# A change to a kernel

A Trainium2 kernel in Tile for eight cores. Each change is traced through the code before it is run; then its result is given, and at the end why.

## The kernel

This version passes the check below.

~~~python
import math
import concourse.bass as bass
import concourse.tile as tile
from concourse import mybir
F32 = mybir.dt.float32
BF16 = mybir.dt.bfloat16
F16 = mybir.dt.float16
U32 = mybir.dt.uint32
ALU = mybir.AluOpType
ACT = mybir.ActivationFunctionType
AX = mybir.AxisListType
LNEXP = "natural_log_exp_and_others"
SILU = "silu_and_others"
def input_shard_spec():
    return {"L0_attn_x": (("core_a", "core_b", "hbm"), None, None)}
def kernel(tc, ins, outs):
    nc = tc.nc
    V, S, G, T, SP = nc.vector, nc.scalar, nc.gpsimd, nc.tensor, nc.sync
    with (
        tc.tile_pool(name="sb", bufs=1) as sb,
        tc.tile_pool(name="hp", bufs=4) as hp,
        tc.tile_pool(name="wk", bufs=2) as wk,
        tc.tile_pool(name="ps", bufs=1, space=bass.MemoryType.PSUM) as ps,
        tc.manual_schedule(engines={mybir.EngineType.Activation, mybir.EngineType.SP}),
    ):
        def st(shape, dt, name):
            return sb.tile(shape, dt, name=name)
        def big():
            return ps.tile([128, 4, 256], F32, name="psA", tag="A", bufs=2)
        def mid(shape=(128, 2, 256), dt=F32):
            return ps.tile(list(shape), dt, name="psB", tag="B", bufs=2)
        def row(n):
            return ins[n].rearrange("(o i) -> o i", o=1)
        xb = st([128, 2, 128], BF16, "xb")
        SP.dma_start(out=xb[:], in_=ins["L0_attn_x"][0].rearrange("(p j) d -> p j d", j=2))
        S.preload_act_table_set(LNEXP)
        w1raw = st([128, 9, 512], BF16, "w1raw")
        w2 = st([128, 9, 512], BF16, "w2")
        wr1 = st([128, 32], BF16, "wr1")
        def load_w1(a, b):
            SP.dma_start(out=w1raw[:, a:b, :], in_=ins["L0_ffn_We1"][a:b].rearrange("e d i -> d e i"))
        def load_w2(a, b):
            SP.dma_start(out=w2[:, a:b, :], in_=ins["L0_ffn_We2"][a:b].rearrange("e (p c) n -> p e (c n)", c=4))
        load_w1(0, 1)
        SP.dma_start(out=wr1[:], in_=ins["L0_ffn_Wr1"][:, :])
        load_w1(1, 3)
        load_w2(0, 2)
        load_w1(3, 5)
        load_w2(2, 4)
        load_w1(5, 7)
        load_w2(4, 6)
        load_w1(7, 8)
        SP.dma_start(out=w1raw[:, 8, :], in_=ins["L0_ffn_Ws1"][:, :])
        load_w2(6, 8)
        SP.dma_start(out=w2[:, 8, :], in_=ins["L0_ffn_Ws2"].rearrange("(p c) n -> p (c n)", c=4))
        vecs = st([8, 128], BF16, "vecs")
        w_in = st([128, 256], BF16, "w_in")
        SP.dma_start(out=w_in[:], in_=ins["L0_attn_W_in"][:, :])
        cwb = st([128, 3, 128], BF16, "cwb")
        SP.dma_start(out=cwb[:], in_=ins["L0_attn_conv_w"].rearrange("k o d -> (o k) d").partition_broadcast(128))
        for i, n in enumerate(("L0_attn_gamma", "L0_attn_beta", "L0_attn_conv_b", "L0_attn_b_dt", "L0_attn_A",
                               "L0_attn_D_skip", "L1_ffn_mu_r", "L1_ffn_mu_k")):
            SP.dma_start(out=vecs[i:i + 1, :], in_=row(n))
        wcat = st([128, 112], BF16, "wcat")
        SP.dma_start(out=wcat[:, 0:64], in_=ins["L0_attn_W_xp"][:, :])
        SP.dma_start(out=wcat[:, 64:80], in_=ins["L0_attn_W_Bg"][:, :])
        SP.dma_start(out=wcat[:, 96:112], in_=ins["L0_attn_W_Cg"][:, :])
        wup = st([112, 128], BF16, "wup")
        SP.dma_start(out=wup[0:64, :], in_=ins["L0_attn_W_dt"][:, :])
        SP.dma_start(out=wup[64:80, :], in_=ins["L0_attn_W_Bp"][:, :])
        SP.dma_start(out=wup[96:112, :], in_=ins["L0_attn_W_Cp"][:, :])
        w_out = st([128, 128], BF16, "w_out")
        SP.dma_start(out=w_out[:], in_=ins["L0_attn_W_out"][:, :])
        lw = st([128, 5, 128], BF16, "lw")
        for i, n in enumerate(("L1_ffn_W_r", "L1_ffn_W_k", "L1_ffn_W_v", "L1_attn_Wv", "L1_attn_Wo")):
            SP.dma_start(out=lw[:, i, :], in_=ins[n][:, :])
        spl = st([64, 128], BF16, "spl")
        SP.dma_start(out=spl[:], in_=ins["L1_attn_splat_positions"][:, :])
        vec2 = st([2, 64], BF16, "vec2")
        SP.dma_start(out=vec2[0:1, :], in_=row("L1_attn_splat_log_scales"))
        SP.dma_start(out=vec2[1:2, :], in_=row("L1_attn_splat_amplitudes"))
        idf = st([128, 128], F32, "idf")
        G.memset(idf[:], 0.0)
        G.affine_select(out=idf[:], in_=idf[:], compare_op=ALU.not_equal, fill=1.0, base=0,
                        pattern=[[-1, 128]], channel_multiplier=1)
        idh = st([128, 128], F16, "idh")
        V.tensor_copy(idh[:], idf[:])
        trk = st([128, 128], BF16, "trk")
        V.tensor_scalar(trk[:], idf[:], idf[:, 127:128], None, ALU.subtract)
        idb = st([128, 128], BF16, "idb")
        V.tensor_copy(idb[:], idf[:])
        xnT_F = [st([128, 256], F16, f"xnTF{i}") for i in range(2)]
        rh = [st([33, 256], F32, f"rh{i}") for i in range(2)]
        G.memset(xnT_F[0][:], 1.0)
        G.memset(rh[0][:], 1.0)
        NB = 2
        b1c = st([128, NB, 4], F32, "b1c")
        G.dma_start(out=b1c[:], in_=ins["L0_ffn_be1"][0:NB].rearrange("e (p c) -> p e c", c=4))
        br1 = st([32, 1], F32, "br1")
        G.dma_start(out=br1[:], in_=ins["L0_ffn_br1"].rearrange("(i o) -> i o", o=1))
        wr2 = st([33, 8], F32, "wr2")
        G.dma_start(out=wr2[0:32, :], in_=ins["L0_ffn_Wr2"][:, :])
        G.dma_start(out=wr2[32:33, :], in_=row("L0_ffn_br2"))
        w1 = st([128, 9, 512], F16, "w1")
        G.dma_start(out=w1[127:128, 0:8, :], in_=ins["L0_ffn_be1"].rearrange("(o e) i -> o e i", o=1))
        G.dma_start(out=w1[127:128, 8, :], in_=row("L0_ffn_bs1"))
        b2 = st([9, 128], F16, "b2")
        G.dma_start(out=b2[0:8, :], in_=ins["L0_ffn_be2"][:, :])
        G.dma_start(out=b2[8:9, :], in_=row("L0_ffn_bs2"))
        iota8 = st([128, 8], F32, "iota8")
        for e in range(8):
            G.memset(iota8[:, e:e + 1], float(e))
        ec = st([128, 2, 8], F32, "ec")
        G.memset(ec[:], math.e)
        ech = st([128, 2], F32, "ech")
        G.memset(ech[:], math.exp(0.5))
        b2d = st([9, 128], F16, "b2d")
        G.tensor_scalar(b2d[:], b2[:], 2.0, 0.0, ALU.mult, ALU.add)
        G.memset(xnT_F[1][:], 1.0)
        G.memset(rh[1][:], 1.0)
        ones = st([128, 128], F32, "ones")
        G.memset(ones[:], 1.0)
        onesh = st([128, 64], F16, "onesh")
        G.memset(onesh[:], 1.0)
        def stats(x, name):
            mv = st([128, 2, 2], F32, name + "mv")
            for j in range(2):
                bs = wk.tile([128, 6], F32, name="bs", tag="bs")
                V.bn_stats(bs[:], x[:, j, :])
                V.bn_aggr(mv[:, j, :], bs[:])
            return mv
        eps1 = st([128, 2], F32, "eps1")
        V.memset(eps1[:, 0:1], 1e-5)
        V.memset(eps1[:, 1:2], 1e-10)
        def rstd_of(mv, name, a=1.0, which=0):
            r = st([128, 2], F32, name + "rs")
            S.activation(r[:], mv[:, :, 1], ACT.Ln, bias=eps1[:, which:which + 1], scale=a)
            S.activation(r[:], r[:], ACT.Exp, scale=-0.5)
            return r
        def normalize(x, mv, r, dt, name):
            xn = st([128, 2, 128], dt, name + "xn")
            for j in range(2):
                V.tensor_scalar(xn[:, j, :], x[:, j, :], mv[:, j, 0:1], r[:, j:j + 1], ALU.subtract, ALU.mult)
            return xn
        def transpose2(xn, dt):
            ident = idh if dt == F16 else idf
            p = mid((128, 2, 128), dt)
            for j in range(2):
                T.transpose(p[:, j, :], xn[:, j, :], ident[:])
            return p
        def tview(ap):
            return ap.rearrange("q (p j) -> q j p", j=2)
        def derive_w1(e):
            p = mid((128, 512))
            T.matmul(p[:], trk[:], w1raw[:, e, :], start=True, stop=True)
            V.tensor_copy(w1[0:127, e, :], p[0:127, :])
        def moe(x, idx, first):
            nm = f"F{idx}"
            mv = stats(x, nm)
            r = rstd_of(mv, nm)
            S.preload_act_table_set(SILU)
            xn = normalize(x, mv, r, F16, nm)
            p = transpose2(xn, F16)
            pf = p[:].rearrange("q j t -> q (j t)")
            xnT = xnT_F[idx]
            xnP = st([128, 256], F16, nm + "xnP")
            V.tensor_copy(xnP[:], pf)
            V.tensor_copy(xnT[0:127, :], pf[0:127])
            pr = mid((32, 256))
            T.matmul(pr[:], wr1[:], xnP[:], start=True, stop=True)
            V.tensor_scalar(rh[idx][0:32, :], pr[:], br1[:], 0.0, ALU.add, ALU.max)
            pl = mid((128, 2, 8))
            for j in range(2):
                T.matmul(pl[:, j, :], rh[idx][:, j * 128:(j + 1) * 128], wr2[:], start=True, stop=True)
            lg = st([128, 2, 8], F32, nm + "lg")
            V.tensor_copy(lg[:], pl[:])
            m8 = st([128, 2, 8], F32, nm + "m8")
            i8 = st([128, 2, 8], U32, nm + "i8")
            for j in range(2):
                V.max(m8[:, j, :], lg[:, j, :])
            dd = st([128, 2, 8], F32, nm + "dd")
            V.tensor_tensor(dd[:], m8[:], m8[:, :, 0:1].broadcast_to([128, 2, 8]), ALU.subtract)
            ex = st([128, 2, 8], F32, nm + "ex")
            G.tensor_tensor(ex[:], ec[:], dd[:], ALU.pow)
            for j in range(2):
                V.max_index(i8[:, j, :], m8[:, j, :], lg[:, j, :])
            i8f = st([128, 2, 2], F32, nm + "i8f")
            V.tensor_copy(i8f[:], i8[:, :, 0:2])
            sm = st([128, 2], F32, nm + "sm")
            V.reduce_sum(sm[:], ex[:], axis=AX.X)
            V.reciprocal(sm[:], sm[:])
            q = st([128, 2], F32, nm + "q")
            V.scalar_tensor_tensor(q[:], ex[:, :, 1], 1.0, sm[:], ALU.subtract, ALU.mult)
            G.tensor_tensor(q[:], ech[:], q[:], ALU.pow)
            wsel = st([128, 2, 2], F32, nm + "wsel")
            V.tensor_scalar(wsel[:, 0, :], q[:], 1.0, 2.0, ALU.add, ALU.mult)
            V.reciprocal(wsel[:, 0, :], wsel[:, 0, :])
            V.tensor_scalar(wsel[:, 1, :], wsel[:, 0, :], -1.0, 0.5, ALU.mult, ALU.add)
            wg = st([128, 2, 9], F32, nm + "wg")
            wg2 = st([128, 2, 8], F32, nm + "wg2")
            G.memset(wg[:, :, 8:9], 0.5)
            for j in range(2):
                G.tensor_scalar(wg[:, j, 0:8], iota8[:], i8f[:, j, 0:1], wsel[:, 0, j:j + 1], ALU.is_equal, ALU.mult)
                G.tensor_scalar(wg2[:, j, :], iota8[:], i8f[:, j, 1:2], wsel[:, 1, j:j + 1], ALU.is_equal, ALU.mult)
            G.tensor_tensor(wg[:, :, 0:8], wg[:, :, 0:8], wg2[:], ALU.add)
            acc = st([128, 2, 128], F32, nm + "acc")
            wgT = st([9, 2, 128], F16, nm + "wgT")
            for e in range(9):
                cols = first and e < NB
                if first and not cols:
                    derive_w1(e)
                pa = big()
                for c in range(4):
                    lw_ = (w1raw if cols else w1)[:, e, :].rearrange("q (p c) -> q c p", c=4)[:, c, :]
                    T.matmul(pa[:, c, :], lw_, (xnP if cols else xnT)[:], start=True, stop=True)
                h = hp.tile([128, 4, 256], F16, name="h", tag="h")
                if cols:
                    for c in range(4):
                        S.activation(h[:, c, :], pa[:, c, :], ACT.Silu, bias=b1c[:, e, c:c + 1])
                else:
                    S.activation(h[:], pa[:], ACT.Silu)
                py = ps.tile([128, 2, 128], F32, name="psY", tag="Y", bufs=2)
                if e == 8:
                    pw = mid((9, 2, 128))
                    for j in range(2):
                        T.transpose(pw[:, j, :], wg[:, j, :], idf[:])
                    V.tensor_copy(wgT[:], pw[:])
                for j in range(2):
                    if e == 8:
                        T.matmul(py[:, j, :], wgT[:, j, :], b2d[:], start=True, stop=False)
                    for c in range(4):
                        T.matmul(py[:, j, :], h[:, c, j * 128:(j + 1) * 128], w2[:, e, c * 128:(c + 1) * 128],
                                 start=(c == 0 and e < 8), stop=(c == 3))
                for j in range(2):
                    V.scalar_tensor_tensor(acc[:, j, :], py[:, j, :], 0.5 if e == 8 else wg[:, j, e:e + 1],
                                           (x if e == 0 else acc)[:, j, :], ALU.mult, ALU.add)
            S.preload_act_table_set(LNEXP)
            return acc
        x1 = moe(xb, 0, True)
        pv = mid((128, 16), BF16)
        T.transpose(pv[:, 0:8], vecs[0:8, :], idb[0:8, 0:8])
        vt = st([128, 8], F32, "vt")
        V.tensor_copy(vt[:], pv[:, 0:8])
        gamma, beta, convb, bdt, Acol, Dcol, mur, muk = [vt[:, i:i + 1] for i in range(8)]
        winf = st([128, 128], F32, "winf")
        G.tensor_copy(winf[:], w_in[:, 128:256])
        wconv = st([128, 3, 128], F32, "wconv")
        for k in range(3):
            G.tensor_tensor(wconv[:, k, :], w_in[:, 0:128], cwb[:, k, :], ALU.mult)
        woutf = st([128, 128], F32, "woutf")
        G.tensor_copy(woutf[:], w_out[:])
        pc = mid((112, 128), BF16)
        T.transpose(pc[0:80, :], wcat[:, 0:80], idb[:])
        T.transpose(pc[96:112, :], wcat[:, 96:112], idb[:])
        wcatT = st([112, 128], BF16, "wcatT")
        V.tensor_copy(wcatT[0:80, :], pc[0:80, :])
        V.tensor_copy(wcatT[96:112, :], pc[96:112, :])
        wdbc = st([128, 3, 128], F32, "wdbc")
        for i, (a, b) in enumerate(((0, 64), (64, 80), (96, 112))):
            pm = mid((128, 128))
            T.matmul(pm[:], wcatT[a:b, :], wup[a:b, :], start=True, stop=True)
            V.tensor_copy(wdbc[:, i, :], pm[:])
        xT = st([128, 258], F32, "AxT")
        G.memset(xT[:, 0:1], 0.0)
        G.memset(xT[:, 257:258], 0.0)
        mv = stats(x1, "A")
        r2 = rstd_of(mv, "A2", 1.0 + 1e-5, 1)
        r = rstd_of(mv, "A")
        S.preload_act_table_set(SILU)
        xn = normalize(x1, mv, r2, F32, "A")
        p = transpose2(xn, F32)
        V.tensor_scalar(tview(xT[:, 1:257]), p[:], gamma, beta, ALU.mult, ALU.add)
        px = mid((128, 256))
        for k in range(3):
            T.matmul(px[:], wconv[:, k, :], xT[:, k:k + 256], start=(k == 0), stop=(k == 2))
        pz = mid((128, 256))
        T.matmul(pz[:], winf[:], xT[:, 1:257], start=True, stop=True)
        xa = st([128, 256], F32, "xa")
        S.activation(xa[:], px[:], ACT.Silu, bias=convb)
        sz = st([128, 256], F32, "sz")
        S.activation(sz[:], pz[:], ACT.Silu)
        S.preload_act_table_set(LNEXP)
        pd = big()
        for i in range(3):
            T.matmul(pd[:, i, :], wdbc[:, i, :], xa[:], start=True, stop=True)
        ab = st([128, 256], F32, "ab")
        V.tensor_scalar(ab[:], pd[:, 0, :], bdt, 40.0, ALU.add, ALU.min)
        S.activation(ab[:], ab[:], ACT.Exp)
        S.activation(ab[:], ab[:], ACT.Ln, bias=1.0)
        dl = st([128, 256], F32, "dl")
        V.scalar_tensor_tensor(dl[:], pd[:, 0, :], bdt, ab[:], ALU.add, ALU.max)
        dA = st([128, 256], F32, "dA")
        S.activation(dA[:], dl[:], ACT.Exp, scale=Acol)
        u = st([128, 256], F32, "u")
        V.tensor_tensor(u[:], pd[:, 1, :], xa[:], ALU.mult)
        V.tensor_tensor(u[:], u[:], dl[:], ALU.mult)
        hs = st([128, 256], F32, "hs")
        V.tensor_tensor_scan(hs[:], dA[:], u[:], 0.0, ALU.mult, ALU.add)
        cs = st([128, 256], F32, "cs")
        V.tensor_tensor(cs[:], pd[:, 2, :], sz[:], ALU.mult)
        xd = st([128, 256], F32, "xd")
        V.scalar_tensor_tensor(xd[:], xa[:], Dcol, sz[:], ALU.mult, ALU.mult)
        base = st([128, 2, 128], F32, "Abase")
        for j in range(2):
            V.tensor_scalar(base[:, j, :], x1[:, j, :], mv[:, j, 0:1], r[:, j:j + 1], ALU.subtract, ALU.mult)
        G.tensor_tensor(base[:], base[:], x1[:], ALU.add)
        V.tensor_tensor(hs[:], hs[:], cs[:], ALU.mult)
        po = mid((128, 2, 128))
        for j in range(2):
            T.matmul(po[:, j, :], tview(xd[:])[:, j, :], woutf[:], start=True, stop=False)
            T.matmul(po[:, j, :], tview(hs[:])[:, j, :], woutf[:], start=False, stop=True)
        x2 = st([128, 2, 128], F32, "x2")
        V.tensor_tensor(x2[:], base[:], po[:], ALU.add)
        for e in range(NB):
            derive_w1(e)
        x3 = moe(x2, 1, False)
        mu1 = st([128, 2], F32, "mu1")
        V.tensor_scalar(mu1[:], vt[:, 6:8], -1.0, 1.0, ALU.mult, ALU.add)
        pv2 = mid((64, 2), BF16)
        T.transpose(pv2[:], vec2[:], idb[0:2, 0:2])
        la = st([64, 2], F32, "la")
        V.tensor_copy(la[:], pv2[:])
        lwT = st([128, 4, 128], BF16, "lwT")
        for i in range(4):
            pt = mid((128, 128), BF16)
            T.transpose(pt[:], lw[:, i, :], idb[:])
            V.tensor_copy(lwT[:, i, :], pt[:])
        wr_f = st([128, 2, 128], F32, "wr_f")
        G.tensor_scalar(wr_f[:, 0, :], lwT[:, 0, :], mur, None, ALU.mult)
        G.tensor_scalar(wr_f[:, 1, :], lwT[:, 0, :], mu1[:, 0:1], None, ALU.mult)
        wr_h = st([128, 2, 128], F16, "wr_h")
        G.tensor_copy(wr_h[:], wr_f[:])
        wk_h = st([128, 2, 128], F16, "wk_h")
        G.tensor_scalar(wk_h[:, 0, :], lwT[:, 1, :], muk, None, ALU.mult)
        G.tensor_scalar(wk_h[:, 1, :], lwT[:, 1, :], mu1[:, 1:2], None, ALU.mult)
        wv_q = st([128, 128], BF16, "wv_q")
        G.tensor_scalar(wv_q[:], lwT[:, 2, :], 0.25, None, ALU.mult)
        pm = mid((128, 128))
        T.matmul(pm[:], lwT[:, 3, :], lw[:, 4, :], start=True, stop=True)
        wvo = st([128, 128], F16, "wvo")
        V.tensor_copy(wvo[:], pm[:])
        pp = mid((128, 64), BF16)
        T.transpose(pp[:], spl[:], idb[0:64, 0:64])
        pm2 = st([128, 64], F16, "pm2")
        V.tensor_scalar(pm2[:], pp[:], -2.0, None, ALU.mult)
        pT = st([128, 64], F32, "pT")
        V.tensor_copy(pT[:], pp[:])
        pT2 = st([128, 64], F32, "pT2")
        G.tensor_tensor(pT2[:], pT[:], pT[:], ALU.mult)
        spf = st([64, 128], F32, "spf")
        p2c = st([64, 1], F32, "p2c")
        G.tensor_tensor(spf[:], spl[:], spl[:], ALU.mult)
        V.reduce_sum(p2c[:], spf[:], axis=AX.X)
        a2 = st([64, 1], F32, "a2")
        V.tensor_tensor(a2[:], la[:, 1:2], la[:, 1:2], ALU.mult)
        qc = st([64, 1], F32, "qc")
        S.activation(qc[:], la[:, 0:1], ACT.Exp, scale=-2.0)
        V.tensor_scalar(qc[:], qc[:], -0.5, None, ALU.mult)
        pq = mid((128, 64))
        qd = st([64, 64], F32, "qd")
        V.tensor_scalar(qd[:], idf[0:64, 0:64], qc[:], None, ALU.mult)
        T.matmul(pq[:], ones[0:64, :], qd[:], start=True, stop=True)
        qb = st([128, 64], F32, "qb")
        V.tensor_copy(qb[:], pq[:])
        def cmix(x, nm, fine, out_dt):
            mv = stats(x, nm)
            r = rstd_of(mv, nm)
            S.preload_act_table_set(SILU)
            dt = F32 if fine else F16
            xn = normalize(x, mv, r, dt, nm)
            p = transpose2(xn, dt)
            xh = st([128, 257], F16, nm + "xh")
            G.memset(xh[:, 0:1], 0.0)
            V.tensor_copy(tview(xh[:, 1:257]), p[:])
            if fine:
                xt = st([128, 257], F32, nm + "xt")
                G.memset(xt[:, 0:1], 0.0)
                S.copy(tview(xt[:, 1:257]), p[:])
                wr = wr_f
            else:
                xt, wr = xh, wr_h
            pk = mid((128, 256))
            T.matmul(pk[:], wk_h[:, 0, :], xh[:, 1:257], start=True, stop=False)
            T.matmul(pk[:], wk_h[:, 1, :], xh[:, 0:256], start=False, stop=True)
            pr = mid((128, 2, 128))
            for j in range(2):
                T.matmul(pr[:, j, :], tview(xt[:, 1:257])[:, j, :], wr[:, 0, :], start=True, stop=False)
                T.matmul(pr[:, j, :], tview(xt[:, 0:256])[:, j, :], wr[:, 1, :], start=False, stop=True)
            rk = st([128, 256], F32, nm + "rk")
            S.activation(rk[:], pk[:], ACT.Relu)
            ka = st([128, 256], F16, nm + "ka")
            V.tensor_tensor(ka[:], pk[:], rk[:], ALU.mult)
            pv = mid((128, 2, 128))
            for j in range(2):
                T.matmul(pv[:, j, :], tview(ka[:])[:, j, :], wv_q[:], start=True, stop=True)
            th = st([128, 2, 128], F32, nm + "th")
            S.activation(th[:], pr[:], ACT.Tanh, scale=0.5)
            V.scalar_tensor_tensor(th[:], th[:], 1.0, pv[:], ALU.add, ALU.mult)
            y = st([128, 2, 128], out_dt, nm + "y")
            V.tensor_tensor(y[:], th[:], x[:], ALU.add)
            return y
        x4 = cmix(x3, "K", True, F32)
        S.preload_act_table_set(LNEXP)
        mv = stats(x4, "Gs")
        r = rstd_of(mv, "Gs")
        xn = normalize(x4, mv, r, F16, "Gs")
        p = transpose2(xn, F16)
        pf = p[:].rearrange("q j t -> q (j t)")
        xh = st([128, 256], F16, "Gxh")
        V.tensor_copy(xh[:], pf)
        xq = st([128, 256], F16, "Gxq")
        S.activation(xq[:], pf, ACT.Square)
        pg = mid((128, 2, 64))
        for j in range(2):
            T.matmul(pg[:, j, :], xh[:, j * 128:(j + 1) * 128], pm2[:], start=True, stop=False)
            T.matmul(pg[:, j, :], xq[:, j * 128:(j + 1) * 128], onesh[:], start=False, stop=False)
            T.matmul(pg[:, j, :], ones[:], pT2[:], start=False, stop=True)
        pgT = mid((64, 256))
        T.matmul(pgT[:], pm2[:], xh[:], start=True, stop=False)
        T.matmul(pgT[:], onesh[:], xq[:], start=False, stop=True)
        pvv = ps.tile([128, 2, 128], F32, name="psY", tag="Y", bufs=2)
        for j in range(2):
            T.matmul(pvv[:, j, :], xh[:, j * 128:(j + 1) * 128], wvo[:], start=True, stop=True)
        v1 = st([128, 2, 129], BF16, "v1")
        G.memset(v1[:, :, 128:129], 1.0)
        S.copy(v1[:, :, 0:128], pvv[:])
        ga = st([128, 2, 64], F32, "ga")
        for j in range(2):
            V.scalar_tensor_tensor(ga[:, j, :], pg[:, j, :], 0.0, qb[:], ALU.max, ALU.mult)
        ge = st([128, 2, 64], BF16, "ge")
        S.activation(ge[:], ga[:], ACT.Exp)
        gaT = st([64, 256], F32, "gaT")
        V.tensor_scalar(gaT[:], pgT[:], p2c[:], 0.0, ALU.add, ALU.max)
        geT = st([64, 256], BF16, "geT")
        S.activation(geT[:], gaT[:], ACT.Exp, scale=qc[:])
        pM = mid((64, 129))
        for j in range(2):
            T.matmul(pM[:], ge[:, j, :], v1[:, j, :], start=(j == 0), stop=(j == 1))
        Mb = st([64, 129], BF16, "Mb")
        V.tensor_scalar(Mb[:], pM[:], a2[:], None, ALU.mult)
        pO = mid((128, 2, 129))
        for j in range(2):
            T.matmul(pO[:, j, :], geT[:, j * 128:(j + 1) * 128], Mb[:], start=True, stop=True)
        rd = st([128, 2], F32, "rd")
        V.tensor_scalar(rd[:], pO[:, :, 128], 1e-8, None, ALU.add)
        V.reciprocal(rd[:], rd[:])
        x5 = st([128, 2, 128], F32, "x5")
        for j in range(2):
            V.scalar_tensor_tensor(x5[:, j, :], pO[:, j, 0:128], rd[:, j:j + 1], x4[:, j, :], ALU.mult, ALU.add)
        y = cmix(x5, "L", False, BF16)
        every = st([128, 8, 256], BF16, "every")
        with tc.collective(replica_groups=[list(range(8))], shared_outs=[every[:]], sems=1) as cc:
            (recv,) = cc.sems
            cc.remote_dma_broadcast_einops(every[:], y[:].rearrange("p j d -> p (j d)"), remote_sem=recv,
                                           repeat="R p f -> S p R f")
            cc.wait_inc(recv, 16, acquire=[every[:]])
        SP.dma_start(out=outs[0].rearrange("r (p j) d -> p r (j d)", j=2), in_=every[:])
~~~

## The check

Each version is built for the chip and then run in the instruction-level simulator with its race detector on. The run must end, and the outputs must be finite and agree with the reference within bounds. A version can fail by a data race, a semaphore race, a deadlock, NaN or inf, wrong values, a read of memory that it has not written, or a refusal by the build. The simulator fills memory that was never written with NaN and refuses most reads of bytes that still belong to an earlier tile. Tile gives a tile its slot at its first write; tiles of one tag take their slots in the order in which the code first writes them, while other ready work may be reordered; a deadlock over slots is found when the kernel is built.

## Change 1, to the kernel above

~~~diff
--- before.py
+++ after.py
@@ -41,9 +41,17 @@
             SP.dma_start(out=w1raw[:, a:b, :], in_=ins["L0_ffn_We1"][a:b].rearrange("e d i -> d e i"))
         def load_w2(a, b):
             SP.dma_start(out=w2[:, a:b, :], in_=ins["L0_ffn_We2"][a:b].rearrange("e (p c) n -> p e (c n)", c=4))
+        NB = 2
+        b1r = st([128, NB, 4], BF16, "b1r")
+        br1 = st([32, 1], BF16, "br1")
+        wr2r = st([33, 8], BF16, "wr2r")
         load_w1(0, 1)
         SP.dma_start(out=wr1[:], in_=ins["L0_ffn_Wr1"][:, :])
+        SP.dma_start(out=b1r[:], in_=ins["L0_ffn_be1"][0:NB].rearrange("e (p c) -> p e c", c=4))
+        SP.dma_start(out=br1[:], in_=ins["L0_ffn_br1"].rearrange("(i o) -> i o", o=1))
         load_w1(1, 3)
+        SP.dma_start(out=wr2r[0:32, :], in_=ins["L0_ffn_Wr2"][:, :])
+        SP.dma_start(out=wr2r[32:33, :], in_=row("L0_ffn_br2"))
         load_w2(0, 2)
         load_w1(3, 5)
         load_w2(2, 4)
@@ -79,6 +87,13 @@
         vec2 = st([2, 64], BF16, "vec2")
         SP.dma_start(out=vec2[0:1, :], in_=row("L1_attn_splat_log_scales"))
         SP.dma_start(out=vec2[1:2, :], in_=row("L1_attn_splat_amplitudes"))
+        wz = st([128, 512], BF16, "wz")
+        V.memset(wz[:], 0.0)
+        def warm(n):
+            p = mid((128, 512))
+            for _ in range(n):
+                T.matmul(p[:], wz[:, 0:128], wz[:], start=True, stop=True)
+        warm(11)
         idf = st([128, 128], F32, "idf")
         G.memset(idf[:], 0.0)
         G.affine_select(out=idf[:], in_=idf[:], compare_op=ALU.not_equal, fill=1.0, base=0,
@@ -93,35 +108,25 @@
         rh = [st([33, 256], F32, f"rh{i}") for i in range(2)]
         G.memset(xnT_F[0][:], 1.0)
         G.memset(rh[0][:], 1.0)
-        NB = 2
-        b1c = st([128, NB, 4], F32, "b1c")
-        G.dma_start(out=b1c[:], in_=ins["L0_ffn_be1"][0:NB].rearrange("e (p c) -> p e c", c=4))
-        br1 = st([32, 1], F32, "br1")
-        G.dma_start(out=br1[:], in_=ins["L0_ffn_br1"].rearrange("(i o) -> i o", o=1))
-        wr2 = st([33, 8], F32, "wr2")
-        G.dma_start(out=wr2[0:32, :], in_=ins["L0_ffn_Wr2"][:, :])
-        G.dma_start(out=wr2[32:33, :], in_=row("L0_ffn_br2"))
         w1 = st([128, 9, 512], F16, "w1")
         G.dma_start(out=w1[127:128, 0:8, :], in_=ins["L0_ffn_be1"].rearrange("(o e) i -> o e i", o=1))
         G.dma_start(out=w1[127:128, 8, :], in_=row("L0_ffn_bs1"))
         b2 = st([9, 128], F16, "b2")
         G.dma_start(out=b2[0:8, :], in_=ins["L0_ffn_be2"][:, :])
         G.dma_start(out=b2[8:9, :], in_=row("L0_ffn_bs2"))
-        iota8 = st([128, 8], F32, "iota8")
+        iota = st([128, 2, 8], F32, "iota")
         for e in range(8):
-            G.memset(iota8[:, e:e + 1], float(e))
-        ec = st([128, 2, 8], F32, "ec")
-        G.memset(ec[:], math.e)
-        ech = st([128, 2], F32, "ech")
-        G.memset(ech[:], math.exp(0.5))
-        b2d = st([9, 128], F16, "b2d")
-        G.tensor_scalar(b2d[:], b2[:], 2.0, 0.0, ALU.mult, ALU.add)
+            G.memset(iota[:, :, e:e + 1], float(e))
         G.memset(xnT_F[1][:], 1.0)
         G.memset(rh[1][:], 1.0)
         ones = st([128, 128], F32, "ones")
         G.memset(ones[:], 1.0)
         onesh = st([128, 64], F16, "onesh")
         G.memset(onesh[:], 1.0)
+        b2d = st([9, 128], F16, "b2d")
+        G.tensor_scalar(b2d[:], b2[:], 2.0, 0.0, ALU.mult, ALU.add)
+        b1c = st([128, NB, 4], F32, "b1c")
+        wr2 = st([33, 8], F32, "wr2")
         def stats(x, name):
             mv = st([128, 2, 2], F32, name + "mv")
             for j in range(2):
@@ -168,6 +173,9 @@
             V.tensor_copy(xnT[0:127, :], pf[0:127])
             pr = mid((32, 256))
             T.matmul(pr[:], wr1[:], xnP[:], start=True, stop=True)
+            if first:
+                V.tensor_copy(wr2[:], wr2r[:])
+                V.tensor_copy(b1c[:], b1r[:])
             V.tensor_scalar(rh[idx][0:32, :], pr[:], br1[:], 0.0, ALU.add, ALU.max)
             pl = mid((128, 2, 8))
             for j in range(2):
@@ -181,28 +189,37 @@
             dd = st([128, 2, 8], F32, nm + "dd")
             V.tensor_tensor(dd[:], m8[:], m8[:, :, 0:1].broadcast_to([128, 2, 8]), ALU.subtract)
             ex = st([128, 2, 8], F32, nm + "ex")
-            G.tensor_tensor(ex[:], ec[:], dd[:], ALU.pow)
-            for j in range(2):
-                V.max_index(i8[:, j, :], m8[:, j, :], lg[:, j, :])
-            i8f = st([128, 2, 2], F32, nm + "i8f")
-            V.tensor_copy(i8f[:], i8[:, :, 0:2])
+            dn = st([128, 2, 8], F32, nm + "dn")
             sm = st([128, 2], F32, nm + "sm")
-            V.reduce_sum(sm[:], ex[:], axis=AX.X)
-            V.reciprocal(sm[:], sm[:])
             q = st([128, 2], F32, nm + "q")
-            V.scalar_tensor_tensor(q[:], ex[:, :, 1], 1.0, sm[:], ALU.subtract, ALU.mult)
-            G.tensor_tensor(q[:], ech[:], q[:], ALU.pow)
-            wsel = st([128, 2, 2], F32, nm + "wsel")
-            V.tensor_scalar(wsel[:, 0, :], q[:], 1.0, 2.0, ALU.add, ALU.mult)
-            V.reciprocal(wsel[:, 0, :], wsel[:, 0, :])
-            V.tensor_scalar(wsel[:, 1, :], wsel[:, 0, :], -1.0, 0.5, ALU.mult, ALU.add)
+            sel = st([128, 2, 2, 8], F32, nm + "sel")
+            sel2 = st([128, 2, 2, 8], F32, nm + "sel2")
             wg = st([128, 2, 9], F32, nm + "wg")
-            wg2 = st([128, 2, 8], F32, nm + "wg2")
             G.memset(wg[:, :, 8:9], 0.5)
-            for j in range(2):
-                G.tensor_scalar(wg[:, j, 0:8], iota8[:], i8f[:, j, 0:1], wsel[:, 0, j:j + 1], ALU.is_equal, ALU.mult)
-                G.tensor_scalar(wg2[:, j, :], iota8[:], i8f[:, j, 1:2], wsel[:, 1, j:j + 1], ALU.is_equal, ALU.mult)
-            G.tensor_tensor(wg[:, :, 0:8], wg[:, :, 0:8], wg2[:], ALU.add)
+            def gates_exp():
+                S.activation(ex[:], dd[:], ACT.Tanh, scale=0.5)
+                V.tensor_scalar(dn[:], ex[:], -1.0, 1.0, ALU.mult, ALU.add)
+                V.reciprocal(dn[:], dn[:])
+                V.scalar_tensor_tensor(ex[:], ex[:], 1.0, dn[:], ALU.add, ALU.mult)
+                V.reduce_sum(sm[:], ex[:], axis=AX.X)
+                V.reciprocal(sm[:], sm[:])
+                V.scalar_tensor_tensor(q[:], ex[:, :, 1], 1.0, sm[:], ALU.subtract, ALU.mult)
+            def gates_select():
+                for j in range(2):
+                    V.max_index(i8[:, j, :], m8[:, j, :], lg[:, j, :])
+                i8f = st([128, 2, 2], F32, nm + "i8f")
+                V.tensor_copy(i8f[:], i8[:, :, 0:2])
+                for k in range(2):
+                    V.tensor_tensor(sel[:, k, :, :], iota[:], i8f[:, :, k:k + 1].broadcast_to([128, 2, 8]),
+                                    ALU.is_equal)
+                V.tensor_tensor(sel2[:, 0, :, :], sel[:, 0, :, :], sel[:, 1, :, :], ALU.add)
+                V.tensor_tensor(sel2[:, 1, :, :], sel[:, 0, :, :], sel[:, 1, :, :], ALU.subtract)
+                V.tensor_scalar(sel2[:], sel2[:], 0.25, None, ALU.mult)
+            def gates_final():
+                S.activation(q[:], q[:], ACT.Tanh, scale=-0.25)
+                for j in range(2):
+                    V.scalar_tensor_tensor(wg[:, j, 0:8], sel2[:, 1, j, :], q[:, j:j + 1], sel2[:, 0, j, :],
+                                           ALU.mult, ALU.add)
             acc = st([128, 2, 128], F32, nm + "acc")
             wgT = st([9, 2, 128], F16, nm + "wgT")
             for e in range(9):
@@ -219,6 +236,11 @@
                         S.activation(h[:, c, :], pa[:, c, :], ACT.Silu, bias=b1c[:, e, c:c + 1])
                 else:
                     S.activation(h[:], pa[:], ACT.Silu)
+                if e == 1:
+                    gates_exp()
+                    gates_select()
+                if e == 2:
+                    gates_final()
                 py = ps.tile([128, 2, 128], F32, name="psY", tag="Y", bufs=2)
                 if e == 8:
                     pw = mid((9, 2, 128))
~~~

### Trace

1. The diff, hunk by hunk.
   - Hunk 1: moves `NB`; adds `b1r` [128,2,4] BF16, `wr2r` [33,8] BF16, and `br1` as BF16; four SP loads.
   - Hunk 2: adds `wz` [128,512] BF16 and `warm(11)`, eleven matmuls into one tag-B PSUM tile.
   - Hunk 3: drops the GpSimd loads of `b1c`, `br1`, `wr2`; replaces `iota8`, `ec`, `ech` by `iota` [128,2,8]; moves `b2d`; declares `b1c` and `wr2` late.
   - Hunk 4: in `moe`, when `first`, VectorE copies `wr2r` to `wr2` and `b1r` to `b1c`.
   - Hunk 5: replaces the inline gate arithmetic by `gates_exp`, `gates_select`, `gates_final`; adds `dn`, `sel`, `sel2`; removes `wsel`, `wg2`.
   - Hunk 6: calls the first two functions at `e == 1` and the third at `e == 2`, after the Silu of that expert and before its `py`.

2. Loads. `b1r` gets p 0..127, e 0..1, c 0..3, which covers the tile. `wr2r[0:32]` and `wr2r[32:33]` cover all 33 rows, so `V.tensor_copy(wr2[:], wr2r[:])` reads only written bytes. SP issues HWDGE DMAs, and the Trainium skill's DMA page says casting is for GpSimd only. Are the DRAM sources BF16? Their dtype is not printed; SP already loads other vectors and `Wr1` into BF16 tiles, which makes BF16 likely but does not settle it.

3. `br1` as a BF16 [32,1] scalar in `V.tensor_scalar(rh[idx][0:32, :], pr[:], br1[:], 0.0, ALU.add, ALU.max)`. The VectorE page says a [P,1] operand may have its own 1-, 2- or 4-byte dtype and is converted on load. The second scalar is an immediate, so the equal-dtype rule for two pointer scalars is not touched. Closed by that page.

4. `b1c` and `wr2` are written only in the first `moe`. `b1c` is read only when `cols` holds, which needs `first`, and the copy precedes those activations. `wr2` is read in both calls, after the copy in the first. Closed by `if first:` standing before the `pl` matmuls.

5. `warm`. `V.memset(wz[:], 0.0)` writes all 512 columns before the matmuls. `p` is 512 fp32 = 2048 bytes, one bank. Banks: tag A 4096 bytes x 2 = 4, tag B 2, tag Y 2, in all 8, unchanged. Each matmul is `start=True`, all on TensorE in order. Nothing reads `p`. Could it hold a B slot for ever? Its release depends only on the eleven matmuls, whose inputs need only the memset. No cycle.

6. Hunk 3, remaining names. Old readers of `iota8`, `ec`, `ech` all sat in the replaced block; `gates_select` reads `iota`, filled by eight memsets over e = 0..7 for both j. `b2d` is written from `b2` after its two loads are traced, and its first reader is at `e == 8`. Closed.

7. Gate arithmetic. With t = tanh(dd/2), exp(dd) = (1+t)/(1-t). `dn` = 1 - t; dd <= 0, so dn lies between 1 and 2 and the reciprocal is safe. `q` = (ex1 - 1)/sum, as before. The old first weight was 1/(2(1+exp(q/2))) = 0.25(1 + tanh(-q/4)); the second is 0.25(1 - tanh(-q/4)). `sel2[:,0]` is 0.25(s0+s1), `sel2[:,1]` is 0.25(s0-s1), and the final line adds t times the second to the first. The formula agrees.

8. Shapes and engines. `i8f[:, :, k:k + 1].broadcast_to([128, 2, 8])` matches `iota` and `sel[:, k, :, :]`. All operands are in SBUF and start at partition 0. Tanh runs while `SILU` is loaded; the ScalarE page names the hazard of a function missing from the active set, but `cmix` runs `ACT.Tanh` after the same `preload_act_table_set(SILU)`, and that page says the compiler places a load before an activation that needs one. No fault follows.

9. ScalarE is scheduled manually, so its order is Silu(e=0), Silu(e=1), Tanh for `ex`, Silu(e=2), Tanh for `q`. Does Tanh for `ex` wait on something behind it? It needs `dd`, which comes from `m8`, `lg`, `pl`, all earlier. Tanh for `q` needs VectorE work after the first Tanh only. No cycle there.

10. Who writes `wg` before its first read? Before the loop the only write is `G.memset(wg[:, :, 8:9], 0.5)`, column 8. Columns 0..7 are written only in `gates_final`, called under `if e == 2:`. The unchanged end of each trip has `V.scalar_tensor_tensor(acc[:, j, :], py[:, j, :], 0.5 if e == 8 else wg[:, j, e:e + 1], ...)`.
    - Trip e=0: no gate function is called; the accumulation for j=0 reads `wg[:, 0, 0:1]`, for j=1 `wg[:, 1, 0:1]`.
    - Trip e=1: `gates_exp` and `gates_select` run; they write `ex`, `dn`, `sm`, `q`, `i8`, `i8f`, `sel`, `sel2`, not `wg`. The accumulation reads `wg[:, j, 1:2]`.
    - Trip e=2: `gates_final` writes `wg[:, j, 0:8]`, then column 2 is read. Trips 3 to 7 are fine; e=8 uses 0.5.

11. Could Tile place the e=0 accumulation after `gates_final`? Dependencies follow the traced order: the read of column 0 is traced before the write, so the pair is a write-after-read and the write is held behind the read. The order is fixed the wrong way on every schedule. The diff contains no hunk that defers the accumulation.

12. What do those bytes hold? `wg` gets its slot at the memset of column 8. It has its own name in the one-buffer `sb` pool, so no earlier tile of that tag owned the bytes. They are never written, and the simulator fills such memory with NaN. No refusal for an earlier tile's bytes applies. `py * NaN + x` is NaN over all of `acc`, at e=0 of the first `moe`, and it stays NaN through every later add.

13. Weighing. The certain fault is the accumulation for experts 0 and 1 reading `wg` columns that only `gates_final` at `e == 2` fills. It is met early and does not depend on timing; the tile is partly written, so a build check for an unwritten tile is less likely to stop it. The unseen dtype of the SP sources is only a possibility of a refusal. The root is a read before the write, and by the NaN fill it should show as NaN in `acc`; a report as an uninitialised read is the nearest alternative.

Verdict before the run: it produces NaN or inf (chance of passing: 3 in 100).

### Result

The version read memory that it had not written, or went out of bounds.

~~~text
concourse.bass_interp.WorkerFailure: Worker process crashed during simulation: 1 (exit code 1), 2 (exit code 1), 3 (exit code 1), 4 (exit code 1), 5 (exit code 1), 6 (exit code 1), 7 (exit code 1), 8 (exit code 1)
Worker 1 raised RuntimeError: Attempt to read data for sbuf tensor F0wg_268 (id: 56) accessed memory that's uninitialized
(The other workers' errors are in this exception's `raised`, and on stderr.)
~~~

## Trying a fix

Step 10 found this fault: `F0wg_268` is `wg` of the first `moe`, read at e=0 and e=1 before `gates_final`. This repair holds both sums until the gates exist and traces them before expert 2's `py`; this keeps the gate work inside the loop.

~~~diff
--- before.py
+++ after.py
@@ -223,4 +223,9 @@
             acc = st([128, 2, 128], F32, nm + "acc")
             wgT = st([9, 2, 128], F16, nm + "wgT")
+            held = []
+            def accumulate(e, py):
+                for j in range(2):
+                    V.scalar_tensor_tensor(acc[:, j, :], py[:, j, :], 0.5 if e == 8 else wg[:, j, e:e + 1],
+                                           (x if e == 0 else acc)[:, j, :], ALU.mult, ALU.add)
             for e in range(9):
                 cols = first and e < NB
@@ -242,4 +247,6 @@
                 if e == 2:
                     gates_final()
+                    for k in range(2):
+                        accumulate(k, held[k])
                 py = ps.tile([128, 2, 128], F32, name="psY", tag="Y", bufs=2)
                 if e == 8:
@@ -254,7 +261,8 @@
                         T.matmul(py[:, j, :], h[:, c, j * 128:(j + 1) * 128], w2[:, e, c * 128:(c + 1) * 128],
                                  start=(c == 0 and e < 8), stop=(c == 3))
-                for j in range(2):
-                    V.scalar_tensor_tensor(acc[:, j, :], py[:, j, :], 0.5 if e == 8 else wg[:, j, e:e + 1],
-                                           (x if e == 0 else acc)[:, j, :], ALU.mult, ALU.add)
+                if e < 2:
+                    held.append(py)
+                else:
+                    accumulate(e, py)
             S.preload_act_table_set(LNEXP)
             return acc
~~~

Each read of `wg` columns 0 to 7 now follows `gates_final`. Experts 0 and 1 hold both tag-Y slots, and their sums are traced before expert 2's `py` is created. `gates_final` needs Silu of expert 2 and its `pa`, neither of which needs a Y slot, so no cycle is seen. The main risk is a second fault among the new gate lines, or a tolerance missed by the Tanh forms; both look small. Chance of passing: 88 in 100.

The patched version passed the check.

The pass confirms that the order of `wg`'s write and reads was the fault; the patched version was not run on a chip. The patch cures it and keeps the gate work inside the loop. It gives up the early sums of experts 0 and 1, whose two Y slots stay held until `gates_final`, so expert 2's `py` waits for a release. Another place to mend is the calls of all three gate functions, which could stand, in their order, before expert 0's sum; moving `gates_final` alone would make it read `q` and `sel2` before they are written.

## Why change 1 failed

The deciding rule is that Tile takes its dependencies from the traced order, so a read traced before the write stays before it.

In the kernel before the change, the gate lines filled columns 0 to 7 above the loop.

A chip would be harmed too, though not run: the first two experts would be weighted by whatever those SBUF bytes held.

The trace in hindsight. Step 10 decided it, and step 11 rightly kept that order.

Step 12 does not hold in its words "`py * NaN + x` is NaN over all of `acc`": the simulator stopped at the read with "accessed memory that's uninitialized", so the refused sum was not formed. Its words "They are never written" are false as well: `gates_final` fills those columns at e=2, after the reads for experts 0 and 1. Step 13 repeats it in "it should show as NaN in `acc`", though it named the uninitialised read as the alternative. The verdict's "NaN or inf" is wrong for the same reason; that the version would fail was right.

Step 2 left the DRAM dtypes open; the patched version keeps those SP loads and passes, so the build accepts them. Step 8 rested partly on table loading that the code does not print; the patched version keeps both Tanh calls.

To carry over. When a computation is moved from above a loop into a later trip of it, list every read of its result in the earlier trips and check that those reads were deferred as well.
